# A change to a kernel

A Trainium2 kernel in raw Bass. Each change is traced through the code before it is run; then its result is given, and at the end why.

## The inputs

From the reference program:

~~~python
kernel_name = 'mk_dlrm_tower_d1_rec_r8_2e50d0'
~~~

The reference program's inputs, by name, type and shape:

~~~text
dense_ctx: float32 [2048, 16]
ids: int32 [2048, 27]
tbl_0: float32 [1250, 128]
tbl_1: float32 [12500, 128]
tbl_2: float32 [1000, 128]
tbl_3: float32 [1000, 128]
tbl_4: float32 [1250, 128]
tbl_5: float32 [1250, 128]
tbl_6: float32 [1000, 128]
tbl_7: float32 [1000, 128]
tbl_8: float32 [1000, 128]
tbl_9: float32 [125000, 128]
tbl_10: float32 [12500, 128]
tbl_11: float32 [12500, 128]
tbl_12: float32 [1000, 128]
tbl_13: float32 [12500, 128]
tbl_14: float32 [1250, 128]
tbl_15: float32 [12500, 128]
tbl_16: float32 [1000, 128]
tbl_17: float32 [1250, 128]
tbl_18: float32 [1250, 128]
tbl_19: float32 [1000, 128]
tbl_20: float32 [12500, 128]
tbl_21: float32 [1250, 128]
tbl_22: float32 [1000, 128]
tbl_23: float32 [12500, 128]
tbl_24: float32 [1000, 128]
tbl_25: float32 [12500, 128]
tbl_26: float32 [1000, 128]
W_top1: float32 [367, 512]
b_top1: float32 [512]
W_top2: float32 [512, 256]
b_top2: float32 [256]
W_top3: float32 [256, 1]
~~~

## The kernel

This version passes the check below. Parts that the changes do not touch are left out, as marked.

~~~python
import concourse.bass as bass
from concourse import mybir
from contextlib import ExitStack
P = 128
BATCH, D = 2048, 128
FEATURES = 27
DENSE = 16
ONEHOT = [2, 3, 6, 7, 8, 12, 16, 19, 22, 24, 26]
GATHERED = [f for f in range(FEATURES) if f not in ONEHOT]
NG, NO = len(GATHERED), len(ONEHOT)
NO_FIRST = 7
LATE = ONEHOT[NO_FIRST:]
DMA_RING = 4096
BLK = 256
BLOCKS = BATCH // BLK
TILES = BLK // P
NT = BATCH // P
QUAD = 4
NQ = BLK // QUAD
PAD = P // QUAD
VOCAB = 1000
CHUNKS = 8
VP = VOCAB // CHUNKS
PART = 2
PARTS = CHUNKS // PART
MASK_RING = 5
IDB_RING = 3
GROUP = 4
NGR = NG // GROUP
NGR_FIRST = NGR + len(LATE) // GROUP
SLOTS = GATHERED + ONEHOT
SLOT = FEATURES
RING = 5
def looked_up(b):
    return NO if b > 0 else NO_FIRST
def pairs(b):
    return (looked_up(b) + 1) // 2
def lookup(b, f):
    return f if b == 0 else NO_FIRST + NO * (b - 1) + f
def pair(b, v):
    return v if b == 0 else pairs(0) + pairs(1) * (b - 1) + v
def groups(t):
    return NGR if t >= TILES else NGR_FIRST
def group(t, g):
    return NGR_FIRST * min(t, TILES) + NGR * max(t - TILES, 0) + g
def group_slot(g):
    return GROUP * g if g < NGR else NG + NO_FIRST
UNIT_Q = 8
UNITS = NQ // UNIT_Q
UNITS_TILE = UNITS // TILES
H1, H2 = 512, 256
M1, M2 = H1 // P, H2 // P
MLP_STEPS = M1 + M2 + 1
MLP_FREED = M2 + 1
STRIDE = FEATURES + 1
KMAX = 13
I_CHUNKS = [(0, 9), (9, 18), (18, 26)]
DENSE_HALF = DENSE // 2
DENSE_AT = 9 * KMAX
FAR_AT = 8 * KMAX
BIAS_AT = FAR_AT + 13
K_ROWS = [DENSE_AT + DENSE_HALF, DENSE_AT + DENSE_HALF, BIAS_AT + 1]
PARTS_UNTIL = [6, 12, 18, 24, 29, 34, 39, NO * PARTS]
SPLIT_Z_AT, LAYER1_AT, SPLIT_H1_AT, LAYER2_AT, LAYER3_AT = 3, (3, 4, 5, 6), (5, 7), 7, 0
LATE_LAYER2_AT, LATE_LAYER3_AT = 4, 5
GROUPS_AT = {0: [0], 1: [1], 2: [2], 3: [3, 4]}
FIRST_GROUPS_AT = {1: 0, 2: 1, 3: 2, 5: 3, 6: 4}
def unit_parts(u):
    return [(k // PARTS, k % PARTS) for k in range(PARTS_UNTIL[u - 1] if u > 0 else 0, PARTS_UNTIL[u])]
def build(nc, ids_gather, ids_onehot, dense, tables, w1, b1, w2, b2, w3, y):
    f32, f32r, i32 = mybir.dt.float32, mybir.dt.float32r, mybir.dt.int32
    ALU = mybir.AluOpType
    ACT = mybir.ActivationFunctionType
    dots_dram = nc.dram_tensor("dots_dram", (BLOCKS, P, FEATURES * NQ), f32).ap()
    with ExitStack() as ctx:
        def sb(name, shape, dt):
            return ctx.enter_context(nc.sbuf_tensor(name, shape, dt))
        def pb(name, shape):
            return ctx.enter_context(nc.psum_tensor(name, shape, f32))
        def sem(name):
            return ctx.enter_context(nc.semaphore(name))
# ... lines 82 to 88 left out
        dots = sb("dots", [P, 2, FEATURES * NQ], f32)
        zT = sb("zT", [P, 3, BLK], f32)
        z_hi = sb("z_hi", [P, 3, BLK], f32r)
        z_lo = sb("z_lo", [P, 3, BLK], f32r)
        w1_hi = sb("w1_hi", [P, 3, H1], f32r)
        w1_lo = sb("w1_lo", [P, 3, H1], f32r)
        w2_hi = sb("w2_hi", [P, M1, H2], f32r)
        w2_lo = sb("w2_lo", [P, M1, H2], f32r)
        w3_sb = sb("w3_sb", [P, M2], f32)
        b2_sb = sb("b2_sb", [P, M2], f32)
        h1_hi = sb("h1_hi", [P, M1, BLK], f32r)
        h1_lo = sb("h1_lo", [P, M1, BLK], f32r)
        h2 = sb("h2", [P, M2, BLK], f32)
# ... lines 102 to 104 left out
        STAGES = 6
        staged = [emb[0:VP, 1, k * CHUNKS * D:(k + 1) * CHUNKS * D] for k in range(STAGES)]
        w1_staged = dots[:, 1, 0:3 * H1].rearrange("p (c n) -> p c n", c=3)
        w2_staged = [zT[:, c, :] for c in range(3)] + [h2[:, 0, :]]
        samples = [emb[:, k, :].rearrange("p (b s) -> p b s", s=SLOT) for k in range(2)]
        Y_ROWS, Y_COLS = PAD * (QUAD - 1) + 1, BLK // QUAD
        y_sb = h2[0:Y_ROWS, 0, 0:Y_COLS]
        tile_ps = pb("tile_ps", [P, 2, 512])
        onehot_ps = pb("onehot_ps", [P, 2, 512])
        dots_ps = pb("dots_ps", [P, 2, 512])
        mlp_ps = pb("mlp_ps", [P, 2, 512])
# ... lines 116 to 131 left out
        tile_ps_empty = sem("tile_ps_empty")
        onehot_ps_empty = sem("onehot_ps_empty")
        dots_ps_full = sem("dots_ps_full")
        dots_ps_empty = sem("dots_ps_empty")
        mlp_ps_full = sem("mlp_ps_full")
        mlp_ps_empty = sem("mlp_ps_empty")
        dots_out = [sem(f"dots_out{k}") for k in range(2)]
        last_out = [sem(f"last_out{q}") for q in range(TILES)]
        z_in = [sem(f"z_in{c}") for c in range(3)]
        last_z_in = [sem(f"last_z_in{c}") for c in range(3)]
        dense_in = sem("dense_in")
        z_hi_ready = sem("z_hi_ready")
        z_split = sem("z_split")
# ... lines 145 to 148 left out
        ones_ready = sem("ones_ready")
        h1_hi_ready = sem("h1_hi_ready")
        h1_split = sem("h1_split")
        y_out = sem("y_out")
        block = ctx.enter_context(nc.Block())
        LAST = BLOCKS - 1
        LAST_HALF = FEATURES * NQ // TILES
        def dots_store(b, at, src, ng, s):
            dst = bass.AP(dots_dram.tensor, b * P * FEATURES * NQ + at + s * ng,
                          [[FEATURES * QUAD * ng, PAD], [QUAD * ng, FEATURES], [1, ng]])
            return dst, src[PAD * s:PAD * (s + 1), :].rearrange("p (j g) -> p j g", g=ng)
        def layer1_halves(b):
            if b < LAST:
                return [[mlp_ps[:, k, i * BLK:(i + 1) * BLK] for i in range(2)] for k in range(M1 // 2)]
            return [[ps[:, i, 0:BLK] for i in range(2)] for ps in (mlp_ps, onehot_ps)]
        def layer1_half(b, k):
            if b < LAST:
                return mlp_ps[:, k, :].rearrange("p (m b) -> p m b", m=2)
            return (mlp_ps, onehot_ps)[k][:, :, 0:BLK]
        @block.sync
        def _(sp):
            def load_idb(b, f):
                n = lookup(b, f)
                if n >= IDB_RING:
                    sp.wait_ge(mask_ready, PARTS * (n - IDB_RING + 1))
                sp.dma_start(idb[:, n % IDB_RING, :],
                             ids_onehot[f:f + 1, b * BLK:(b + 1) * BLK].broadcast_to([P, BLK])
                             ).then_inc(idb_in[n % IDB_RING], 16)
            def load_table(f):
                if f >= STAGES:
                    sp.wait_ge(lo_ready, f - STAGES + 1)
                for a, z in ((0, 112), (112, VP)):
                    sp.dma_start(staged[f % STAGES][a:z, :],
                                 tables[ONEHOT[f]].rearrange("(p c) d -> p (c d)", c=CHUNKS)[a:z, :]
                                 ).then_inc(table_in[f], 16)
            def load_weights():
                row = 0
                for c, rows_in in enumerate(K_ROWS[:2] + [BIAS_AT]):
                    sp.dma_start(w1_staged[0:rows_in, c, :], w1[row:row + rows_in, :]).then_inc(w1_in, 16)
                    row += rows_in
                sp.dma_start(w1_staged[BIAS_AT:BIAS_AT + 1, 2, :], b1).then_inc(w1_in, 16)
                for c in range(M1):
                    sp.dma_start(w2_staged[c], w2[c * P:(c + 1) * P, :]).then_inc(weights_in, 16)
                sp.dma_start(w3_sb[:, :], w3).then_inc(weights_in, 16)
                sp.dma_start(b2_sb[:, :], b2).then_inc(weights_in, 16)
            def load_dense(b):
                if b == 0:
                    sp.wait_ge(ones_ready, 1)
                else:
                    sp.wait_ge(z_split, 3 * b)
                sp.dma_start(zT[DENSE_AT:DENSE_AT + DENSE_HALF, 0:2, :],
                             dense[:, b * BLK:(b + 1) * BLK].rearrange("(c p) x -> p c x", c=2)
                             ).then_inc(dense_in, 16)
            def store_dots(b, at, src, ng, landed, samples_of_quad=range(QUAD)):
                for s in samples_of_quad:
                    sp.dma_start(*dots_store(b, at, src, ng, s)).then_inc(landed, 16)
            def load_z(b, at, cols, ng, arrived):
                row, first = QUAD * ng, b * P * FEATURES * NQ + at
                for c, (a, z) in enumerate(I_CHUNKS):
                    src = bass.AP(dots_dram.tensor, first + (STRIDE * a + 1) * row,
                                  [[row, KMAX], [STRIDE * row, z - a], [1, row]])
                    sp.dma_start(zT[0:(z - a) * KMAX, c, cols], src).then_inc(arrived[c], 16)
                src = bass.AP(dots_dram.tensor, first + (KMAX + 1) * row, [[STRIDE * row, 13], [1, row]])
                sp.dma_start(zT[FAR_AT:FAR_AT + 13, 2, cols], src).then_inc(arrived[2], 16)
            def store_y(b):
                sp.wait_ge(mlp_ps_empty, MLP_FREED * (b + 1))
                sp.dma_start(y[0:1, b * BLK:(b + 1) * BLK].rearrange("o (q n) -> (o q) n", q=QUAD),
                             h2[0:Y_ROWS:PAD, 0, 0:Y_COLS]).then_inc(y_out, 16)
            sp.dma_start(idx[:, :], ids_gather).then_inc(idx_in, 16)
            for f in range(IDB_RING):
                load_idb(0, f)
# ... lines 220 to 228 left out
            for b in range(BLOCKS):
                if b > 0:
                    sp.wait_ge(dots_ps_empty, UNITS * b)
                    store_dots(b - 1, 0, dots[:, (b - 1) % 2, :], NQ, dots_out[(b - 1) % 2])
                if b < LAST:
                    load_idb(b + 1, IDB_RING)
                if b > 0:
                    load_dense(b - 1)
                    sp.wait_ge(dots_out[(b - 1) % 2], 16 * QUAD * ((b - 1) // 2 + 1))
                    load_z(b - 1, 0, slice(0, BLK), NQ, z_in)
                if b < LAST:
                    load_idb(b + 1, IDB_RING + 1)
                if 2 <= b < LAST:
# ... lines 242 to 248 left out
            for q in range(TILES):
                sp.wait_ge(dots_ps_empty, UNITS * LAST + UNITS_TILE * (q + 1))
                store_dots(LAST, q * P * LAST_HALF, dots[:, LAST % 2, q * LAST_HALF:(q + 1) * LAST_HALF],
                           NQ // TILES, last_out[q], range(QUAD) if q == 0 else range(QUAD // 2))
                if q == 0:
                    load_dense(LAST)
                sp.wait_ge(last_out[q], 16 * QUAD)
                load_z(LAST, q * P * LAST_HALF, slice(q * P, (q + 1) * P), NQ // TILES,
                       z_in if q == 0 else last_z_in)
                if q == 0:
                    store_y(LAST - 2)
            store_y(LAST - 1)
            sp.wait_ge(y_out, 16 * LAST)
            store_y(LAST)
            sp.wait_ge(y_out, 16 * BLOCKS)
        @block.gpsimd
        def _(pool):
            nc.gpsimd.iota(cmp_i[:, :], pattern=[[1, CHUNKS]], base=0, channel_multiplier=CHUNKS
                           ).then_inc(cmp_iota, 1)
            nc.gpsimd.memset(ident[:, :], 0.0).then_inc(ident_zeroed, 1)
            pool.wait_ge(ident_zeroed, 1)
            nc.gpsimd.affine_select(out=ident[:, :], in_=ident[:, :], compare_op=ALU.not_equal, fill=1.0,
                                    base=0, pattern=[[-1, P]], channel_multiplier=1).then_inc(ident_ready, 1)
            pool.wait_ge(ident_ready, 1)
            pool.wait_ge(idx_in, 16)
            for t in range(NT):
                for g in range(groups(t)):
                    n = group(t, g)
                    if n >= RING:
                        pool.wait_ge(tile_ps_full, n - RING + 1)
                    for i in range(GROUP):
                        feature, at = SLOTS[group_slot(g) + i], GROUP * n + i
                        nc.gpsimd.indirect_dma_start(
                            rows[:, n % RING, i, :], None, tables[feature][:, :],
                            bass.IndirectOffsetOnAxis(idx[:, at:at + 1], 0)
                            ).then_inc(gathered[n % RING], 16)
        @block.scalar
        def _(act):
            def split_hi(f):
                act.wait_ge(table_in[f], 32)
                nc.scalar.copy(tab_hi[0:VP, f, :, :].rearrange("p c d -> p (c d)"), staged[f % STAGES]
                               ).then_inc(hi_ready, 1)
            def empty_onehot(b, v):
                a, z = 2 * v, min(2 * v + 2, looked_up(b))
                act.wait_ge(mask_used, PARTS * lookup(b, z))
                nc.scalar.copy(samples[b % 2][:, :, NG + a:NG + z],
                               onehot_ps[:, pair(b, v) % 2, 0:(z - a) * BLK].rearrange(
                                   "p (k b) -> p b k", k=z - a)
                               ).then_inc(onehot_ps_empty, 1)
            def empty_group(t, g):
                b, q, at = t // TILES, t % TILES, group_slot(g)
                n = group(t, g)
                act.wait_ge(tile_ps_full, n + 1)
                nc.scalar.copy(samples[b % 2][:, q * P:(q + 1) * P, at:at + GROUP],
                               tile_ps[:, n % 2, :].rearrange("p (k b) -> p b k", k=GROUP)
                               ).then_inc(tile_ps_empty, 1)
            def empty_dots(b, u):
                act.wait_ge(dots_ps_full, UNITS * b + u + 1)
                if u == 0 and b == 1:
                    act.wait_ge(w1_lo_ready, 1)
                if u == 0 and b >= 2:
                    act.wait_ge(dots_out[b % 2], 16 * QUAD * (b // 2))
                if b < LAST:
                    dst = dots[:, b % 2, :].rearrange("p (j g) -> p j g", g=NQ)
# ... lines 313 to 317 left out
                nc.scalar.copy(dst[:, :, at:at + UNIT_Q],
                               dots_ps[:, u % 2, 0:UNIT_Q * FEATURES].rearrange("p (c j) -> p j c", c=UNIT_Q)
                               ).then_inc(dots_ps_empty, 1)
            def relu1(b, k):
                act.wait_ge(mlp_ps_full, MLP_STEPS * b + 2 * k + 2)
                nc.scalar.activation(h1_hi[:, 2 * k:2 * k + 2, :], layer1_half(b, k), ACT.Relu
                                     ).then_inc(h1_hi_ready, 1)
            def relu2(b):
                if b > 0:
                    act.wait_ge(y_out, 16 * b)
                for m in range(M2 if b < LAST else M2 - 1):
                    act.wait_ge(mlp_ps_full, MLP_STEPS * b + M1 + m + 1)
                    nc.scalar.activation(h2[:, m, :], mlp_ps[:, m, 0:BLK], ACT.Relu, bias=b2_sb[:, m:m + 1]
                                         ).then_inc(mlp_ps_empty, 1)
            def empty_y(b):
                act.wait_ge(mlp_ps_full, MLP_STEPS * (b + 1))
                nc.scalar.copy(y_sb, mlp_ps[0:Y_ROWS, 0, 0:Y_COLS]).then_inc(mlp_ps_empty, 1)
            def split_w1_hi():
                act.wait_ge(w1_in, 16 * 4)
                for c in range(3):
                    moved = nc.scalar.copy(w1_hi[0:K_ROWS[c], c, :], w1_staged[0:K_ROWS[c], c, :])
                moved.then_inc(w1_hi_ready, 1)
            def split_w2_hi():
                act.wait_ge(weights_in, 16 * (M1 + 2))
                for c in range(M1):
                    moved = nc.scalar.copy(w2_hi[:, c, :], w2_staged[c])
                moved.then_inc(w2_hi_ready, 1)
# ... lines 345 to 354 left out
            for b in range(BLOCKS):
                for u in range(UNITS):
                    t = TILES * b + u // UNITS_TILE + 1
                    for g in GROUPS_AT[u % UNITS_TILE]:
                        if t < NT and g < groups(t):
                            if t == TILES and g == 0:
                                act.wait_ge(lo_ready, NO)
                            empty_group(t, g)
                    empty_dots(b, u)
                    if b < LAST:
                        for f, h in unit_parts(u):
                            if h == PARTS - 1 and (f % 2 == 1 or f == NO - 1):
                                if b == 0 and f == 1:
                                    act.wait_ge(lo_ready, NO)
                                empty_onehot(b + 1, f // 2)
                    if b == 0 and u == 4:
                        split_w1_hi()
                    if b == 0 and u == 5:
                        split_w2_hi()
                    if 1 < b < LAST and u == LAYER3_AT:
                        empty_y(b - 2)
                    if b == LAST and u == LATE_LAYER2_AT:
                        relu2(b - 2)
                    if b == LAST and u == LATE_LAYER3_AT:
                        empty_y(b - 2)
                    if 0 < b < LAST:
# ... lines 381 to 383 left out
                        if u == LAYER2_AT and b < LAST - 1:
                            relu2(b - 1)
            act.wait_ge(dots_ps_empty, UNITS * BLOCKS)
            for s in range(QUAD // 2, QUAD):
                act.dma_start(*dots_store(LAST, (TILES - 1) * P * LAST_HALF, dots[:, LAST % 2, (TILES - 1) * LAST_HALF:],
                                          NQ // TILES, s)).then_inc(last_out[TILES - 1], 16)
            for b in (LAST - 1, LAST):
                for k in range(M1 // 2):
                    relu1(b, k)
                relu2(b)
                empty_y(b)
        @block.vector
        def _(dve):
            def masks(b, f, h):
                k = lookup(b, f)
                if h == 0:
                    dve.wait_ge(idb_in[k % IDB_RING], 16 * (k // IDB_RING + 1))
                n = PARTS * k + h
                if n >= MASK_RING:
                    dve.wait_ge(mask_used, n - MASK_RING + 1)
                for c in range(PART):
                    at = h * PART + c
                    made = nc.vector.tensor_scalar(mask[0:VP, n % MASK_RING, c, :],
                                                   idb[0:VP, k % IDB_RING, :],
                                                   cmp[0:VP, at:at + 1], None, ALU.is_equal)
                made.then_inc(mask_ready, 1)
            def split_lo(f):
                dve.wait_ge(hi_ready, f + 1)
                nc.vector.tensor_tensor(
                    tab_lo[0:VP, f, :, :].rearrange("p c d -> p (c d)"), staged[f % STAGES],
                    tab_hi[0:VP, f, :, :].rearrange("p c d -> p (c d)").bitcast(f32),
                    ALU.subtract).then_inc(lo_ready, 1)
            def split_w1_lo():
                dve.wait_ge(w1_hi_ready, 1)
                for c in range(3):
                    made = nc.vector.tensor_tensor(w1_lo[0:K_ROWS[c], c, :], w1_staged[0:K_ROWS[c], c, :],
                                                   w1_hi[0:K_ROWS[c], c, :].bitcast(f32), ALU.subtract)
                made.then_inc(w1_lo_ready, 1)
            def split_w2_lo():
                dve.wait_ge(w2_hi_ready, 1)
                for c in range(M1):
                    made = nc.vector.tensor_tensor(w2_lo[:, c, :], w2_staged[c],
                                                   w2_hi[:, c, :].bitcast(f32), ALU.subtract)
                made.then_inc(w2_lo_ready, 1)
                dve.wait_ge(w2_lo_ready, 1)
                nc.vector.memset(zT[BIAS_AT // 32 * 32:P, 2, :], 1.0).then_inc(ones_ready, 1)
            def split_z(b, c):
                if c == 0:
                    dve.wait_ge(dense_in, 16 * (b + 1))
                dve.wait_ge(z_in[c], (32 if c == 2 else 16) * (b + 1))
                if b == LAST:
                    dve.wait_ge(last_z_in[c], 32 if c == 2 else 16)
                nc.vector.tensor_copy(z_hi[0:K_ROWS[c], c, :], zT[0:K_ROWS[c], c, :]
                                      ).then_inc(z_hi_ready, 1)
                dve.wait_ge(z_hi_ready, 3 * b + c + 1)
                nc.vector.tensor_tensor(z_lo[0:K_ROWS[c], c, :], zT[0:K_ROWS[c], c, :],
                                        z_hi[0:K_ROWS[c], c, :].bitcast(f32), ALU.subtract
                                        ).then_inc(z_split, 1)
            def split_h1(b, k):
                dve.wait_ge(h1_hi_ready, M1 // 2 * b + k + 1)
                lo, hi = [x[:, 2 * k:2 * k + 2, :] for x in (h1_lo, h1_hi)]
                nc.vector.scalar_tensor_tensor(lo, layer1_half(b, k), 0.0, hi.bitcast(f32), ALU.max,
                                               ALU.subtract).then_inc(h1_split, 1)
            def relu2_half():
                dve.wait_ge(mlp_ps_full, MLP_STEPS * LAST + M1 + M2)
                nc.vector.tensor_scalar(h2[:, 1, :], mlp_ps[:, 1, 0:BLK], b2_sb[:, 1:2], 0.0, ALU.add, ALU.max
                                        ).then_inc(mlp_ps_empty, 1)
            dve.wait_ge(cmp_iota, 1)
            nc.vector.tensor_copy(cmp[:, :], cmp_i[:, :]).then_inc(cmp_ready, 1)
            nc.vector.memset(dots_ps[:, :, :], 0.0).then_inc(dots_ps_zero, 1)
            dve.wait_ge(cmp_ready, 1)
            for f in range(NO_FIRST):
                for h in range(PARTS):
# ... lines 457 to 473 left out
                        split_w1_lo()
                    if b == 0 and u == 5:
                        split_w2_lo()
            for b in (LAST - 1, LAST):
                for c in range(3):
                    split_z(b, c)
                for k in range(M1 // 2):
                    split_h1(b, k)
            relu2_half()
        @block.tensor
        def _(pe):
            def onehot(b, f, h):
                n = pair(b, f // 2)
                if f % 2 == 0 and h == 0 and n >= 2:
                    pe.wait_ge(onehot_ps_empty, n - 1)
                if b == 0 and h == 0:
                    pe.wait_ge(lo_ready, f + 1)
                if b == 1 and h == 0 and f >= NO_FIRST:
                    pe.wait_ge(lo_ready, f + 1)
                out = onehot_ps[:, n % 2, f % 2 * BLK:(f % 2 + 1) * BLK]
                k = PARTS * lookup(b, f) + h
                pe.wait_ge(mask_ready, k + 1)
                for c in range(PART):
                    at = h * PART + c
                    nc.tensor.matmul(out, tab_hi[0:VP, f, at, :], mask[0:VP, k % MASK_RING, c, :],
                                     start=(at == 0), stop=False)
                    done = nc.tensor.matmul(out, tab_lo[0:VP, f, at, :], mask[0:VP, k % MASK_RING, c, :],
                                            start=False, stop=(at == CHUNKS - 1))
                done.then_inc(mask_used, 1)
            def tile_group(t, g):
                n = group(t, g)
                if n >= 2:
                    pe.wait_ge(tile_ps_empty, n - 1)
                pe.wait_ge(gathered[n % RING], 16 * GROUP * (n // RING + 1))
                for i in range(GROUP):
                    done = nc.tensor.transpose(tile_ps[:, n % 2, i * P:(i + 1) * P], rows[:, n % RING, i, :],
                                               ident[:, :])
                done.then_inc(tile_ps_full, 1)
            def dot_unit(b, u):
                n = UNITS * b + u
                if n >= 2:
                    pe.wait_ge(dots_ps_empty, n - 1)
                if u % UNITS_TILE == 0:
                    pe.wait_ge(tile_ps_empty, group(TILES * b + u // UNITS_TILE + 1, 0))
                    pe.wait_ge(onehot_ps_empty, pair(b + 1, 0))
                for i in range(UNIT_Q):
                    for s in range(QUAD):
                        sample = samples[b % 2][:, (u * UNIT_Q + i) * QUAD + s, 0:FEATURES]
                        done = nc.tensor.matmul(
                            dots_ps[PAD * s:PAD * s + FEATURES, u % 2, i * FEATURES:(i + 1) * FEATURES],
                            sample, sample, start=True, stop=True)
                done.then_inc(dots_ps_full, 1)
            def product(out, w_hi, w_lo, x_hi, x_lo, first, last):
                nc.tensor.matmul(out, w_hi, x_hi, start=first, stop=False)
                nc.tensor.matmul(out, w_lo, x_hi, start=False, stop=False)
                return nc.tensor.matmul(out, w_hi, x_lo, start=False, stop=last)
            def layer1(b, m):
                if m == 0 and b > 0:
                    pe.wait_ge(mlp_ps_empty, MLP_FREED * b)
                if m == 0 and b == 0:
                    pe.wait_ge(w1_lo_ready, 1)
                for c in range(3):
                    if m == 0:
                        pe.wait_ge(z_split, 3 * b + c + 1)
                    k, cols = K_ROWS[c], slice(m * P, (m + 1) * P)
                    done = product(layer1_halves(b)[m // 2][m % 2],
                                   w1_hi[0:k, c, cols], w1_lo[0:k, c, cols],
                                   z_hi[0:k, c, :], z_lo[0:k, c, :], c == 0, c == 2)
                done.then_inc(mlp_ps_full, 1)
            def layer2(b):
                if b == 0:
                    pe.wait_ge(w2_lo_ready, 1)
                for m in range(M2):
                    for c in range(M1):
                        if m == 0 and c % 2 == 0:
                            pe.wait_ge(h1_split, M1 // 2 * b + c // 2 + 1)
                        cols = slice(m * P, (m + 1) * P)
                        done = product(mlp_ps[:, m, 0:BLK], w2_hi[:, c, cols], w2_lo[:, c, cols],
                                       h1_hi[:, c, :], h1_lo[:, c, :], c == 0, c == M1 - 1)
                    done.then_inc(mlp_ps_full, 1)
            def layer3(b):
                if b == 0:
                    pe.wait_ge(weights_in, 16 * (M1 + 2))
                pe.wait_ge(mlp_ps_empty, MLP_FREED * b + M2)
                for c in range(M2):
                    for q in range(QUAD):
                        if b < LAST:
                            at = q * NQ // QUAD
                            x = h2[:, c, :].rearrange("p (s g) -> p g s", s=QUAD)[:, at:at + NQ // QUAD, :]
                        else:
                            at = q % 2 * NQ // QUAD
                            x = h2[:, c, q // 2 * P:(q // 2 + 1) * P].rearrange(
                                "p (s g) -> p g s", s=QUAD)[:, at:at + NQ // QUAD, :]
                        done = nc.tensor.matmul(mlp_ps[PAD * q:PAD * q + 1, 0, 0:Y_COLS], w3_sb[:, c:c + 1], x,
                                                start=(c == 0), stop=(c == M2 - 1))
                done.then_inc(mlp_ps_full, 1)
            def last_layers():
                pe.wait_ge(mlp_ps_empty, MLP_FREED * LAST)
                for c in range(3):
                    pe.wait_ge(z_split, 3 * LAST + c + 1)
                    for m in range(M1):
                        k, cols = K_ROWS[c], slice(m * P, (m + 1) * P)
                        done = product(layer1_halves(LAST)[m // 2][m % 2], w1_hi[0:k, c, cols], w1_lo[0:k, c, cols],
                                       z_hi[0:k, c, :], z_lo[0:k, c, :], c == 0, c == 2)
                        if c == 2:
                            done.then_inc(mlp_ps_full, 1)
                for c in range(M1):
                    if c % 2 == 0:
                        pe.wait_ge(h1_split, M1 // 2 * LAST + c // 2 + 1)
                    for m in range(M2):
                        cols = slice(m * P, (m + 1) * P)
                        done = product(mlp_ps[:, m, 0:BLK], w2_hi[:, c, cols], w2_lo[:, c, cols],
                                       h1_hi[:, c, :], h1_lo[:, c, :], c == 0, c == M1 - 1)
                        if c == M1 - 1:
                            done.then_inc(mlp_ps_full, 1)
            pe.wait_ge(ident_ready, 1)
            for f in range(NO_FIRST):
                for h in range(PARTS):
                    onehot(0, f, h)
                if f in FIRST_GROUPS_AT:
                    tile_group(0, FIRST_GROUPS_AT[f])
            pe.wait_ge(dots_ps_zero, 1)
            for b in range(BLOCKS):
                for u in range(UNITS):
# ... lines 598 to 616 left out
            for m in range(M1):
                layer1(LAST - 1, m)
            layer2(LAST - 1)
            layer3(LAST - 1)
            last_layers()
            layer3(LAST)
def pair_column(a, c):
    i, j = min(a, c), max(a, c)
    return j * (j - 1) // 2 + i
def layer1_rows():
    pairs = FEATURES * (FEATURES - 1) // 2
    def pair(row):
        return pair_column(SLOTS[row // FEATURES], SLOTS[row % FEATURES])
    order = []
    for c, (a, z) in enumerate(I_CHUNKS):
        order += [pair(STRIDE * i + k) for k in range(1, KMAX + 1) for i in range(a, z)]
        if c < 2:
            order += [pairs + c * DENSE_HALF + i for i in range(DENSE_HALF)]
    order += [pair(STRIDE * i + KMAX + 1) for i in range(13)]
    return order
def kernel(**inputs):
# ... lines 638 to 644 left out
    dense = _np.asarray(inputs["dense_ctx"])
# ... lines 646 to 663 left out
    aps = {k: nc.dram_tensor(k, v.shape, _mybir.dt.from_np(v.dtype), kind="ExternalInput").ap()
           for k, v in arrays.items()}
    y = nc.dram_tensor("y", (1, BATCH), _mybir.dt.float32, kind="ExternalOutput").ap()
# ... lines 667 to 671 left out
~~~

## The check

Each version is built for the chip and then run in the instruction-level simulator with its race detector on. The run must end, and the outputs must be finite and agree with the reference within bounds. A version can fail by a data race, a semaphore race, a deadlock, NaN or inf, wrong values, a read of memory that it has not written, or a refusal by the build. The simulator fills memory that was never written with NaN and refuses most reads of bytes that still belong to an earlier tile.

## Change 1, to the kernel above

~~~diff
--- before.py
+++ after.py
@@ -62,7 +62,8 @@
 K_ROWS = [DENSE_AT + DENSE_HALF, DENSE_AT + DENSE_HALF, BIAS_AT + 1]
 PARTS_UNTIL = [6, 12, 18, 24, 29, 34, 39, NO * PARTS]
 SPLIT_Z_AT, LAYER1_AT, SPLIT_H1_AT, LAYER2_AT, LAYER3_AT = 3, (3, 4, 5, 6), (5, 7), 7, 0
-LATE_LAYER2_AT, LATE_LAYER3_AT = 4, 5
+LATE_LAYER2_AT, LATE_LAYER3_AT = 2, 3
+LOAD_Z_AT = 1
 GROUPS_AT = {0: [0], 1: [1], 2: [2], 3: [3, 4]}
 FIRST_GROUPS_AT = {1: 0, 2: 1, 3: 2, 5: 3, 6: 4}
 def unit_parts(u):
@@ -108,7 +109,6 @@
         w2_staged = [zT[:, c, :] for c in range(3)] + [h2[:, 0, :]]
         samples = [emb[:, k, :].rearrange("p (b s) -> p b s", s=SLOT) for k in range(2)]
         Y_ROWS, Y_COLS = PAD * (QUAD - 1) + 1, BLK // QUAD
-        y_sb = h2[0:Y_ROWS, 0, 0:Y_COLS]
         tile_ps = pb("tile_ps", [P, 2, 512])
         onehot_ps = pb("onehot_ps", [P, 2, 512])
         dots_ps = pb("dots_ps", [P, 2, 512])
@@ -138,6 +138,8 @@
         dots_out = [sem(f"dots_out{k}") for k in range(2)]
         last_out = [sem(f"last_out{q}") for q in range(TILES)]
         z_in = [sem(f"z_in{c}") for c in range(3)]
+        late_z_in = [sem(f"late_z_in{c}") for c in range(3)]
+        late_dense_in = sem("late_dense_in")
         last_z_in = [sem(f"last_z_in{c}") for c in range(3)]
         dense_in = sem("dense_in")
         z_hi_ready = sem("z_hi_ready")
@@ -149,6 +151,7 @@
         ones_ready = sem("ones_ready")
         h1_hi_ready = sem("h1_hi_ready")
         h1_split = sem("h1_split")
+        relu2_half_done = sem("relu2_half_done")
         y_out = sem("y_out")
         block = ctx.enter_context(nc.Block())
         LAST = BLOCKS - 1
@@ -157,14 +160,26 @@
             dst = bass.AP(dots_dram.tensor, b * P * FEATURES * NQ + at + s * ng,
                           [[FEATURES * QUAD * ng, PAD], [QUAD * ng, FEATURES], [1, ng]])
             return dst, src[PAD * s:PAD * (s + 1), :].rearrange("p (j g) -> p j g", g=ng)
-        def layer1_halves(b):
-            if b < LAST:
-                return [[mlp_ps[:, k, i * BLK:(i + 1) * BLK] for i in range(2)] for k in range(M1 // 2)]
-            return [[ps[:, i, 0:BLK] for i in range(2)] for ps in (mlp_ps, onehot_ps)]
-        def layer1_half(b, k):
-            if b < LAST:
-                return mlp_ps[:, k, :].rearrange("p (m b) -> p m b", m=2)
-            return (mlp_ps, onehot_ps)[k][:, :, 0:BLK]
+        def z_loads(b, at, cols, ng):
+            row, first = QUAD * ng, b * P * FEATURES * NQ + at
+            for c, (a, z) in enumerate(I_CHUNKS):
+                yield c, zT[0:(z - a) * KMAX, c, cols], bass.AP(
+                    dots_dram.tensor, first + (STRIDE * a + 1) * row,
+                    [[row, KMAX], [STRIDE * row, z - a], [1, row]])
+            yield 2, zT[FAR_AT:FAR_AT + 13, 2, cols], bass.AP(
+                dots_dram.tensor, first + (KMAX + 1) * row, [[STRIDE * row, 13], [1, row]])
+        def z_loads_tile(q):
+            return z_loads(LAST, q * P * LAST_HALF, slice(q * P, (q + 1) * P), NQ // TILES)
+        def dense_load(b):
+            return (zT[DENSE_AT:DENSE_AT + DENSE_HALF, 0:2, :],
+                    dense[:, b * BLK:(b + 1) * BLK].rearrange("(c p) x -> p c x", c=2))
+        last_quarters = [ps[:, i, 0:BLK] for ps in (tile_ps, onehot_ps) for i in range(2)]
+        def y_ps(b):
+            return dots_ps if b == LAST - 1 else mlp_ps
+        def hidden2(b):
+            return h2 if b < LAST else zT
+        def y_at(b):
+            return h2[0:Y_ROWS, 0, 0:Y_COLS] if b < LAST else zT[0:Y_ROWS, 2, 0:Y_COLS]
         @block.sync
         def _(sp):
             def load_idb(b, f):
@@ -196,24 +211,15 @@
                     sp.wait_ge(ones_ready, 1)
                 else:
                     sp.wait_ge(z_split, 3 * b)
-                sp.dma_start(zT[DENSE_AT:DENSE_AT + DENSE_HALF, 0:2, :],
-                             dense[:, b * BLK:(b + 1) * BLK].rearrange("(c p) x -> p c x", c=2)
-                             ).then_inc(dense_in, 16)
+                sp.dma_start(*dense_load(b)).then_inc(dense_in, 16)
             def store_dots(b, at, src, ng, landed, samples_of_quad=range(QUAD)):
                 for s in samples_of_quad:
                     sp.dma_start(*dots_store(b, at, src, ng, s)).then_inc(landed, 16)
-            def load_z(b, at, cols, ng, arrived):
-                row, first = QUAD * ng, b * P * FEATURES * NQ + at
-                for c, (a, z) in enumerate(I_CHUNKS):
-                    src = bass.AP(dots_dram.tensor, first + (STRIDE * a + 1) * row,
-                                  [[row, KMAX], [STRIDE * row, z - a], [1, row]])
-                    sp.dma_start(zT[0:(z - a) * KMAX, c, cols], src).then_inc(arrived[c], 16)
-                src = bass.AP(dots_dram.tensor, first + (KMAX + 1) * row, [[STRIDE * row, 13], [1, row]])
-                sp.dma_start(zT[FAR_AT:FAR_AT + 13, 2, cols], src).then_inc(arrived[2], 16)
             def store_y(b):
-                sp.wait_ge(mlp_ps_empty, MLP_FREED * (b + 1))
+                sp.wait_ge(mlp_ps_empty, MLP_FREED * (b + 1) if b < LAST else MLP_FREED * (b + 1) - 1)
                 sp.dma_start(y[0:1, b * BLK:(b + 1) * BLK].rearrange("o (q n) -> (o q) n", q=QUAD),
-                             h2[0:Y_ROWS:PAD, 0, 0:Y_COLS]).then_inc(y_out, 16)
+                             h2[0:Y_ROWS:PAD, 0, 0:Y_COLS] if b < LAST else zT[0:Y_ROWS:PAD, 2, 0:Y_COLS]
+                             ).then_inc(y_out, 16)
             sp.dma_start(idx[:, :], ids_gather).then_inc(idx_in, 16)
             for f in range(IDB_RING):
                 load_idb(0, f)
@@ -229,13 +235,13 @@
             for b in range(BLOCKS):
                 if b > 0:
                     sp.wait_ge(dots_ps_empty, UNITS * b)
-                    store_dots(b - 1, 0, dots[:, (b - 1) % 2, :], NQ, dots_out[(b - 1) % 2])
+                    store_dots(b - 1, 0, dots[:, (b - 1) % 2, :], NQ, dots_out[(b - 1) % 2], range(QUAD // 2))
                 if b < LAST:
                     load_idb(b + 1, IDB_RING)
                 if b > 0:
+                    store_dots(b - 1, 0, dots[:, (b - 1) % 2, :], NQ, dots_out[(b - 1) % 2],
+                               range(QUAD // 2, QUAD))
                     load_dense(b - 1)
-                    sp.wait_ge(dots_out[(b - 1) % 2], 16 * QUAD * ((b - 1) // 2 + 1))
-                    load_z(b - 1, 0, slice(0, BLK), NQ, z_in)
                 if b < LAST:
                     load_idb(b + 1, IDB_RING + 1)
                 if 2 <= b < LAST:
@@ -251,12 +257,12 @@
                 store_dots(LAST, q * P * LAST_HALF, dots[:, LAST % 2, q * LAST_HALF:(q + 1) * LAST_HALF],
                            NQ // TILES, last_out[q], range(QUAD) if q == 0 else range(QUAD // 2))
                 if q == 0:
-                    load_dense(LAST)
-                sp.wait_ge(last_out[q], 16 * QUAD)
-                load_z(LAST, q * P * LAST_HALF, slice(q * P, (q + 1) * P), NQ // TILES,
-                       z_in if q == 0 else last_z_in)
-                if q == 0:
                     store_y(LAST - 2)
+            sp.wait_ge(z_split, 3 * LAST)
+            sp.wait_ge(last_out[TILES - 1], 16 * QUAD)
+            for c, dst, src in z_loads_tile(TILES - 1):
+                if c < 2:
+                    sp.dma_start(dst, src).then_inc(last_z_in[c], 16)
             store_y(LAST - 1)
             sp.wait_ge(y_out, 16 * LAST)
             store_y(LAST)
@@ -282,6 +288,19 @@
                             rows[:, n % RING, i, :], None, tables[feature][:, :],
                             bass.IndirectOffsetOnAxis(idx[:, at:at + 1], 0)
                             ).then_inc(gathered[n % RING], 16)
+            pool.wait_ge(z_split, 3 * (LAST - 1))
+            pool.wait_ge(dots_out[(LAST - 1) % 2], 16 * QUAD * ((LAST - 1) // 2 + 1))
+            for c, dst, src in z_loads(LAST - 1, 0, slice(0, BLK), NQ):
+                nc.gpsimd.dma_start(dst, src).then_inc(late_z_in[c], 16)
+            pool.wait_ge(z_split, 3 * LAST)
+            nc.gpsimd.dma_start(*dense_load(LAST)).then_inc(late_dense_in, 16)
+            pool.wait_ge(last_out[0], 16 * QUAD)
+            for c, dst, src in z_loads_tile(0):
+                nc.gpsimd.dma_start(dst, src).then_inc(late_z_in[c], 16)
+            pool.wait_ge(last_out[TILES - 1], 16 * QUAD)
+            for c, dst, src in z_loads_tile(TILES - 1):
+                if c == 2:
+                    nc.gpsimd.dma_start(dst, src).then_inc(last_z_in[c], 16)
         @block.scalar
         def _(act):
             def split_hi(f):
@@ -318,20 +337,31 @@
                 nc.scalar.copy(dst[:, :, at:at + UNIT_Q],
                                dots_ps[:, u % 2, 0:UNIT_Q * FEATURES].rearrange("p (c j) -> p j c", c=UNIT_Q)
                                ).then_inc(dots_ps_empty, 1)
+            def load_z(b):
+                if b == 0:
+                    act.wait_ge(ones_ready, 1)
+                else:
+                    act.wait_ge(z_split, 3 * b)
+                act.wait_ge(dots_out[b % 2], 16 * QUAD * (b // 2 + 1))
+                for c, dst, src in z_loads(b, 0, slice(0, BLK), NQ):
+                    act.dma_start(dst, src).then_inc(z_in[c], 16)
             def relu1(b, k):
                 act.wait_ge(mlp_ps_full, MLP_STEPS * b + 2 * k + 2)
-                nc.scalar.activation(h1_hi[:, 2 * k:2 * k + 2, :], layer1_half(b, k), ACT.Relu
-                                     ).then_inc(h1_hi_ready, 1)
+                nc.scalar.activation(h1_hi[:, 2 * k:2 * k + 2, :].rearrange("p m b -> p (m b)"),
+                                     mlp_ps[:, k, :], ACT.Relu).then_inc(h1_hi_ready, 1)
+            def relu1_quarter(m):
+                act.wait_ge(mlp_ps_full, MLP_STEPS * LAST + m)
+                nc.scalar.activation(h1_hi[:, m, :], last_quarters[m], ACT.Relu).then_inc(h1_hi_ready, 1)
             def relu2(b):
-                if b > 0:
+                if 0 < b < LAST:
                     act.wait_ge(y_out, 16 * b)
                 for m in range(M2 if b < LAST else M2 - 1):
                     act.wait_ge(mlp_ps_full, MLP_STEPS * b + M1 + m + 1)
-                    nc.scalar.activation(h2[:, m, :], mlp_ps[:, m, 0:BLK], ACT.Relu, bias=b2_sb[:, m:m + 1]
+                    nc.scalar.activation(hidden2(b)[:, m, :], mlp_ps[:, m, 0:BLK], ACT.Relu, bias=b2_sb[:, m:m + 1]
                                          ).then_inc(mlp_ps_empty, 1)
             def empty_y(b):
-                act.wait_ge(mlp_ps_full, MLP_STEPS * (b + 1))
-                nc.scalar.copy(y_sb, mlp_ps[0:Y_ROWS, 0, 0:Y_COLS]).then_inc(mlp_ps_empty, 1)
+                act.wait_ge(mlp_ps_full, MLP_STEPS * (b + 1) + (M1 if b == LAST - 1 else 0))
+                nc.scalar.copy(y_at(b), y_ps(b)[0:Y_ROWS, 0, 0:Y_COLS]).then_inc(mlp_ps_empty, 1)
             def split_w1_hi():
                 act.wait_ge(w1_in, 16 * 4)
                 for c in range(3):
@@ -371,6 +401,8 @@
                         split_w1_hi()
                     if b == 0 and u == 5:
                         split_w2_hi()
+                    if 0 < b < LAST and u == LOAD_Z_AT:
+                        load_z(b - 1)
                     if 1 < b < LAST and u == LAYER3_AT:
                         empty_y(b - 2)
                     if b == LAST and u == LATE_LAYER2_AT:
@@ -387,11 +419,14 @@
             for s in range(QUAD // 2, QUAD):
                 act.dma_start(*dots_store(LAST, (TILES - 1) * P * LAST_HALF, dots[:, LAST % 2, (TILES - 1) * LAST_HALF:],
                                           NQ // TILES, s)).then_inc(last_out[TILES - 1], 16)
-            for b in (LAST - 1, LAST):
-                for k in range(M1 // 2):
-                    relu1(b, k)
-                relu2(b)
-                empty_y(b)
+            for k in range(M1 // 2):
+                relu1(LAST - 1, k)
+            relu2(LAST - 1)
+            for m in range(M1):
+                relu1_quarter(m)
+            empty_y(LAST - 1)
+            relu2(LAST)
+            empty_y(LAST)
         @block.vector
         def _(dve):
             def masks(b, f, h):
@@ -430,24 +465,41 @@
             def split_z(b, c):
                 if c == 0:
                     dve.wait_ge(dense_in, 16 * (b + 1))
-                dve.wait_ge(z_in[c], (32 if c == 2 else 16) * (b + 1))
-                if b == LAST:
-                    dve.wait_ge(last_z_in[c], 32 if c == 2 else 16)
+                if b < LAST - 1:
+                    dve.wait_ge(z_in[c], (32 if c == 2 else 16) * (b + 1))
+                else:
+                    dve.wait_ge(late_z_in[c], 32 if c == 2 else 16)
                 nc.vector.tensor_copy(z_hi[0:K_ROWS[c], c, :], zT[0:K_ROWS[c], c, :]
                                       ).then_inc(z_hi_ready, 1)
                 dve.wait_ge(z_hi_ready, 3 * b + c + 1)
                 nc.vector.tensor_tensor(z_lo[0:K_ROWS[c], c, :], zT[0:K_ROWS[c], c, :],
                                         z_hi[0:K_ROWS[c], c, :].bitcast(f32), ALU.subtract
                                         ).then_inc(z_split, 1)
+            def split_z_tile(q, c):
+                if q == 0:
+                    if c == 0:
+                        dve.wait_ge(late_dense_in, 16)
+                    dve.wait_ge(late_z_in[c], (32 if c == 2 else 16) * 2)
+                else:
+                    dve.wait_ge(last_z_in[c], 32 if c == 2 else 16)
+                k, cols = K_ROWS[c], slice(q * P, (q + 1) * P)
+                nc.vector.tensor_copy(z_hi[0:k, c, cols], zT[0:k, c, cols]).then_inc(z_hi_ready, 1)
+                dve.wait_ge(z_hi_ready, 3 * (LAST + q) + c + 1)
+                nc.vector.tensor_tensor(z_lo[0:k, c, cols], zT[0:k, c, cols], z_hi[0:k, c, cols].bitcast(f32),
+                                        ALU.subtract).then_inc(z_split, 1)
             def split_h1(b, k):
                 dve.wait_ge(h1_hi_ready, M1 // 2 * b + k + 1)
-                lo, hi = [x[:, 2 * k:2 * k + 2, :] for x in (h1_lo, h1_hi)]
-                nc.vector.scalar_tensor_tensor(lo, layer1_half(b, k), 0.0, hi.bitcast(f32), ALU.max,
+                lo, hi = [x[:, 2 * k:2 * k + 2, :].rearrange("p m b -> p (m b)") for x in (h1_lo, h1_hi)]
+                nc.vector.scalar_tensor_tensor(lo, mlp_ps[:, k, :], 0.0, hi.bitcast(f32), ALU.max,
                                                ALU.subtract).then_inc(h1_split, 1)
+            def split_h1_quarter(m):
+                dve.wait_ge(h1_hi_ready, M1 // 2 * LAST + m + 1)
+                nc.vector.scalar_tensor_tensor(h1_lo[:, m, :], last_quarters[m], 0.0, h1_hi[:, m, :].bitcast(f32),
+                                               ALU.max, ALU.subtract).then_inc(h1_split, 1)
             def relu2_half():
                 dve.wait_ge(mlp_ps_full, MLP_STEPS * LAST + M1 + M2)
-                nc.vector.tensor_scalar(h2[:, 1, :], mlp_ps[:, 1, 0:BLK], b2_sb[:, 1:2], 0.0, ALU.add, ALU.max
-                                        ).then_inc(mlp_ps_empty, 1)
+                nc.vector.tensor_scalar(hidden2(LAST)[:, 1, :], mlp_ps[:, 1, 0:BLK], b2_sb[:, 1:2], 0.0, ALU.add,
+                                        ALU.max).then_inc(relu2_half_done, 1)
             dve.wait_ge(cmp_iota, 1)
             nc.vector.tensor_copy(cmp[:, :], cmp_i[:, :]).then_inc(cmp_ready, 1)
             nc.vector.memset(dots_ps[:, :, :], 0.0).then_inc(dots_ps_zero, 1)
@@ -474,11 +526,15 @@
                         split_w1_lo()
                     if b == 0 and u == 5:
                         split_w2_lo()
-            for b in (LAST - 1, LAST):
+            for c in range(3):
+                split_z(LAST - 1, c)
+            for k in range(M1 // 2):
+                split_h1(LAST - 1, k)
+            for q in range(TILES):
                 for c in range(3):
-                    split_z(b, c)
-                for k in range(M1 // 2):
-                    split_h1(b, k)
+                    split_z_tile(q, c)
+            for m in range(M1):
+                split_h1_quarter(m)
             relu2_half()
         @block.tensor
         def _(pe):
@@ -536,7 +592,7 @@
                     if m == 0:
                         pe.wait_ge(z_split, 3 * b + c + 1)
                     k, cols = K_ROWS[c], slice(m * P, (m + 1) * P)
-                    done = product(layer1_halves(b)[m // 2][m % 2],
+                    done = product(mlp_ps[:, m // 2, m % 2 * BLK:(m % 2 + 1) * BLK],
                                    w1_hi[0:k, c, cols], w1_lo[0:k, c, cols],
                                    z_hi[0:k, c, :], z_lo[0:k, c, :], c == 0, c == 2)
                 done.then_inc(mlp_ps_full, 1)
@@ -554,32 +610,37 @@
             def layer3(b):
                 if b == 0:
                     pe.wait_ge(weights_in, 16 * (M1 + 2))
-                pe.wait_ge(mlp_ps_empty, MLP_FREED * b + M2)
+                pe.wait_ge(mlp_ps_empty, MLP_FREED * b + (M2 if b < LAST else M2 - 1))
+                if b == LAST:
+                    pe.wait_ge(relu2_half_done, 1)
+                if b == LAST - 1:
+                    pe.wait_ge(dots_ps_empty, UNITS * BLOCKS)
                 for c in range(M2):
                     for q in range(QUAD):
                         if b < LAST:
                             at = q * NQ // QUAD
-                            x = h2[:, c, :].rearrange("p (s g) -> p g s", s=QUAD)[:, at:at + NQ // QUAD, :]
+                            x = hidden2(b)[:, c, 0:BLK].rearrange("p (s g) -> p g s", s=QUAD)[:, at:at + NQ // QUAD, :]
                         else:
                             at = q % 2 * NQ // QUAD
-                            x = h2[:, c, q // 2 * P:(q // 2 + 1) * P].rearrange(
+                            x = hidden2(b)[:, c, q // 2 * P:(q // 2 + 1) * P].rearrange(
                                 "p (s g) -> p g s", s=QUAD)[:, at:at + NQ // QUAD, :]
-                        done = nc.tensor.matmul(mlp_ps[PAD * q:PAD * q + 1, 0, 0:Y_COLS], w3_sb[:, c:c + 1], x,
+                        done = nc.tensor.matmul(y_ps(b)[PAD * q:PAD * q + 1, 0, 0:Y_COLS], w3_sb[:, c:c + 1], x,
                                                 start=(c == 0), stop=(c == M2 - 1))
                 done.then_inc(mlp_ps_full, 1)
-            def last_layers():
-                pe.wait_ge(mlp_ps_empty, MLP_FREED * LAST)
+            def last_layer1():
+                pe.wait_ge(tile_ps_empty, group(NT, 0))
                 for c in range(3):
-                    pe.wait_ge(z_split, 3 * LAST + c + 1)
+                    pe.wait_ge(z_split, 3 * (LAST + TILES - 1) + c + 1)
                     for m in range(M1):
                         k, cols = K_ROWS[c], slice(m * P, (m + 1) * P)
-                        done = product(layer1_halves(LAST)[m // 2][m % 2], w1_hi[0:k, c, cols], w1_lo[0:k, c, cols],
+                        done = product(last_quarters[m], w1_hi[0:k, c, cols], w1_lo[0:k, c, cols],
                                        z_hi[0:k, c, :], z_lo[0:k, c, :], c == 0, c == 2)
                         if c == 2:
                             done.then_inc(mlp_ps_full, 1)
+            def last_layer2():
+                pe.wait_ge(mlp_ps_empty, MLP_FREED * (LAST - 1) + M2)
                 for c in range(M1):
-                    if c % 2 == 0:
-                        pe.wait_ge(h1_split, M1 // 2 * LAST + c // 2 + 1)
+                    pe.wait_ge(h1_split, M1 // 2 * LAST + c + 1)
                     for m in range(M2):
                         cols = slice(m * P, (m + 1) * P)
                         done = product(mlp_ps[:, m, 0:BLK], w2_hi[:, c, cols], w2_lo[:, c, cols],
@@ -617,8 +678,9 @@
             for m in range(M1):
                 layer1(LAST - 1, m)
             layer2(LAST - 1)
+            last_layer1()
             layer3(LAST - 1)
-            last_layers()
+            last_layer2()
             layer3(LAST)
 def pair_column(a, c):
     i, j = min(a, c), max(a, c)
~~~

### Trace

1. Hunks, in order.
 - Constants: `LATE_LAYER2_AT, LATE_LAYER3_AT` go from 4, 5 to 2, 3; `LOAD_Z_AT = 1` is new and `y_sb` goes.
 - Semaphores: `late_z_in` (3), `late_dense_in` and `relu2_half_done` are added.
 - Helpers: `z_loads`, `z_loads_tile`, `dense_load`, `last_quarters` (tile_ps and onehot_ps), `y_ps`, `hidden2`, `y_at`.
 - SP: z loads for b<=5 leave, the stores of a block are split around a `load_idb`, and the last tile's c<2 loads stay.
 - Pool: z loads of block 6, dense 7, tile 0, and tile 1's c=2.
 - ACT: `load_z`, `relu1_quarter`, a new tail order.
 - DVE: `split_z_tile`, `split_h1_quarter`, `relu2_half` writing zT.
 - PE: `last_layer1` moves before `layer3(LAST - 1)`, whose output is dots_ps; `last_layer2` uses mlp_ps.

2. Constants: BLOCKS 8, LAST 7, UNITS 8, UNITS_TILE 4, NG 16, NGR 4, NGR_FIRST 5, MLP_STEPS 7, MLP_FREED 3. Five more semaphores is small growth.

3. Do the late positions 2, 3 make a cycle? At (7,2) ACT does `empty_group(15,2)`, `empty_dots(7,2)`, `relu2(5)`; at (7,3) `empty_group(15,3)`, `empty_dots(7,3)`, `empty_y(5)`. The PE loop (lines 598 to 616) is left out. If it uses the same constants, `layer2(5)` needs `h1_split` 12, made in block 6, and `layer3(5)` needs `mlp_ps_empty` 17 from ACT one unit earlier. Either order against the tile groups of t=15 then works. `relu2(5)` waits `y_out` 80, so `store_y(4)`; its line is in the part left out under `if 2 <= b < LAST`, which this change does not touch.

4. Can ACT's `load_z(b-1)` at u=1 block for ever? It waits for `dots_out` 64*((b-1)//2+1). SP issues samples 0 and 1, then `load_idb(b + 1, IDB_RING)`, which waits for the masks of (b+1, f=0), then samples 2 and 3. ACT at u=1 runs parts 6..11, so `empty_onehot(b+1, 0)` comes first, and its `mask_used` wait at lookup(b+1,2) already implies those masks. SP's first wait, `dots_ps_empty` 8b, was met in block b-1. No cycle.

5. Memory order for `load_z(b)`: b=0 waits `ones_ready`, which follows the reads of w2 staging in zT and the memset of rows 96..127. For b=1..5, `z_split` 3b shows `split_z(b-1)` finished with zT. The DRAM read follows all four stores. Dense rows 117..124 are disjoint from rows 0..116; the bias row 117 of c=2 is not touched. `z_in[c]` now counts ACT's DMAs only: 16(b+1), or 32(b+1) for c=2, and the next load cannot start before the split.

6. Block 6 z: Pool waits `z_split` 18 and `dots_out[0]` 256 (blocks 0, 2, 4, 6 at 64 each). `late_z_in` becomes 16, 16, 32, as `split_z(6,c)` asks; `dense_in` reaches 112 from seven SP loads. SP's `load_dense(6)` needs `z_split` 18, from block 6. Pool's later increments of `late_z_in` need `z_split` 21, which follows those waits, so no wait is met by the wrong increments.

7. Last block z: dense 7 comes after `z_split` 21. Tile 0 waits `last_out[0]` 64. Tile 1: c<2 from SP after `z_split` 21 and `last_out[1]` 64 (two stores by SP, two by ACT), c=2 from Pool after the same facts. `split_z_tile(0,c)` waits 32, 32, 64; tile 1 waits 16, 16, 32. `z_hi_ready` waits run 22..24, then 25..27, and match the count. Shapes: row = 4*32 = 128 elements, cols 128 wide. These are plain f32 copies from Pool to SBUF, 117 rows at most; nothing is cast or transposed.

8. Can `split_z_tile` overwrite z_hi under `layer1(6)`? DVE has passed `split_h1(6,1)`, which needs `h1_hi_ready` 14, and so `relu1(6,1)` after `mlp_ps_full` 46, the last of `layer1(6)`. Ordered.

9. `mlp_ps_full` by PE order: layer1(6) 43..46, layer2(6) 47, 48, last_layer1 49..52, layer3(6) 53, last_layer2 54, 55, layer3(7) 56. Waits: relu1 44, 46; relu2(6) 47, 48; `relu1_quarter(m)` 49+m. Does the quarter wait 49 for m=0 fall one short? The count before is 48, so 49 is quarter 0's own increment. `empty_y(6)` waits 49+4=53, relu2(7) 54, `relu2_half` 55, `empty_y(7)` 56. All exact.

10. `mlp_ps_empty`: 18 after empty_y(5), 20 after relu2(6), 21, relu2(7) 22, empty_y(7) 23. Waits: layer3(6) and last_layer2 20, layer3(7) 21+1 plus `relu2_half_done`, store_y(6) 21, store_y(7) 23. They agree.

11. PSUM for `last_layer1`: tile_ps waits group(16,0)=10+56=66, the total. onehot_ps has no wait there, but dot_unit(7,0) on PE already waited pair(8,0)=4+42=46, also the total. The four quarters sit in four distinct banks, so interleaved groups never clear each other's bits; the Trainium skill's PSUM page makes a first matmul clear the whole bank per quadrant. ACT reads bank m while PE writes m+1; DVE reads m after ACT's `h1_hi_ready` 15+m. No shared bank at one time.

12. h1 reuse: quarter writes come after 48 and 49, hence after layer2(6) read h1; DVE's reads ended before `h1_split` 14. `last_layer2` waits 15+c, up to 18, and its two groups lie in banks 0 and 1. Bank reads by relu2(6) ended at 20.

13. dots_ps as y: layer3(6) waits `dots_ps_empty` 64. `empty_y(6)` reads rows 0..96; rows between outputs were set by the memset or by dot matmuls, so nothing is unwritten. It writes h2 after layer3(6) finished reading it. mlp_ps rows for y(7) were all written by layer2.

14. zT as hidden2(7): relu2(7) follows 54, and PE had waited `z_split` 27, so all DVE reads and the DMAs it waited for are finished. Planes 0 and 1 are written over 128 partitions; y uses plane 2 at 56. Dropping relu2(7)'s `y_out` wait is harmless, since store_y(6) reads h2 only. relu2(6) keeps `y_out` 96, and store_y(5) is issued at q==0 after empty_y(5) at (7,3).

15. Tail progress: SP waits `z_split` 21 (Pool loads, DVE), then `last_out[1]`, whose ACT half is issued before relu1(6,0). DVE's split_h1(6) needs only ACT and PE. ACT does quarters before empty_y(6), and PE does last_layer1 before layer3(6). No loop appears. The flattened h1 and mlp_ps views stay contiguous, with one PSUM tensor input per DVE instruction.

16. Weighing: no fault found. The riskiest new access is `hidden2(LAST)` over zT, closed by `pe.wait_ge(z_split, 3 * (LAST + TILES - 1) + c + 1)`. What remains open is the unseen PE loop and the Pool ring with plain DMAs. The forecast is a pass.

Verdict before the run: it passes the check (chance of passing: 85 in 100).

### Result

The version passed the check. It also gave the right result on a Trainium2 chip.

## Why change 1 passed

A near version failed with a data race:

~~~text
RaceCondition: Single-core race (core 0)
WRITE(zT) without proper synchronization with prior op READ(zT) which is DVE instruction #743, but this WRITE is only synchronized with DVE instructions through #741. The current op is SDMA packets on HWDGE queue of SP (qSPDynamicHW) engines 0,1,2,3,4,5,6,7,8,9,10,11,12 (#164 on engine 0).
Prior Instruction I-2965 : DVE TensorTensor wait:S[z_hi_ready]>=19 out=[dt.float32r@z_lo_set:[[768, 125], [1, 256]]] in=[dt.float32@zT_set:[[768, 125], [1, 256]], dt.float32@z_hi_set:[[768, 125], [1, 256]]] op=AluOpType.subtract  update:S[z_split]++1
[cut]
~~~

From that version to this one:

~~~diff
--- before.py
+++ after.py
@@ -259,4 +259,5 @@
                 if q == 0:
                     store_y(LAST - 2)
+            sp.wait_ge(z_split, 3 * LAST)
             sp.wait_ge(last_out[TILES - 1], 16 * QUAD)
             for c, dst, src in z_loads_tile(TILES - 1):
~~~

The easiest place to break is plane 0 of `zT` at the end. SP loads tile 1 of the last block into columns 128 to 255 while the block 6 data there may still be in use by `split_z(LAST - 1, c)`.

The line that keeps it right is `sp.wait_ge(z_split, 3 * LAST)`. `split_z` adds one to `z_split` per plane, so 21 means that all three planes of block 6 have been read. The near version lacks exactly this line. Its SP waits only for `last_out[TILES - 1]`, which shows that the stores of `dots` have landed and says nothing of DVE's reads of `zT`.

The message names the pair: a DVE TensorTensor with `wait:S[z_hi_ready]>=19` and `update:S[z_split]++1`, reading 125 rows of `zT`, against a write from SP's queue. 3 * 6 + 0 + 1 is 19, so the reader is the subtraction of `split_z(6, 0)`. The write is likely the c = 0 load of `z_loads_tile(TILES - 1)`. It is ordered behind DVE only through #741, and the read is #743.

The rule is that a load may overwrite a buffer last read by another engine's compute only after a semaphore shows that this last reader finished. It comes from the message and the code. Pool's c = 2 load of tile 1 follows its own `pool.wait_ge(z_split, 3 * LAST)`.

The trace in hindsight. Step 7 decided it: it puts SP's c<2 loads of tile 1 "after `z_split` 21", and 3 * 7 is 21, the wait whose loss gives the race. Step 15 names that wait again.

Step 16 names `hidden2(LAST)` over `zT` as the riskiest access; the near version broke at the earlier refill of `zT`, which step 7 had closed.

Step 3 rests on the left-out PE loop and on the left-out lines under `if 2 <= b < LAST`. The pass settles, for the simulator, that the positions 2 and 3 make no cycle, and it settles the doubt about plain DMAs on Pool. The chip run gave the right result as well.

To carry over. When loads that refill a buffer move to other queues, check on each queue for a wait on the last reader's semaphore (here `z_split`), apart from the wait that shows the source data has landed.
